# A change to a kernel

A Trainium2 kernel in raw Bass. Each change is traced through the code before it is run; then its result is given, and at the end why.

## The inputs

From the reference program:

~~~python
kernel_name = 'mk_conv_attn_hybrid_d2_conv_nchw256_r2_5ba38e'
~~~

The reference program's inputs, by name, type and shape:

~~~text
x: float32 [2, 128, 32, 32]
L0_conv_wq: float32 [128, 128]
L0_conv_bq: float32 [128]
L0_conv_wk: float32 [128, 128]
L0_conv_bk: float32 [128]
L0_conv_wv: float32 [128, 128]
L0_conv_bv: float32 [128]
L0_conv_gamma: float32 [128]
L0_conv_beta: float32 [128]
L1_attn_Wqkv: float32 [128, 3072]
L1_attn_bqkv: float32 [3072]
L1_attn_W0: float32 [1024, 128]
L1_attn_b0: float32 [128]
L1_ffn_Wr: float32 [128, 8]
L1_ffn_br: float32 [8]
L1_ffn_W1: float32 [8, 128, 256]
L1_ffn_b1: float32 [8, 256]
L1_ffn_W2: float32 [8, 256, 128]
L1_ffn_b2: float32 [8, 128]
L1_ffn_gamma: float32 [128]
L1_ffn_beta: float32 [128]
~~~

## The kernel

This version passes the check below. Parts that the changes do not touch are left out, as marked.

~~~python
from contextlib import ExitStack
import concourse.bass as bass
# ... lines 3 to 8 stand in the diff
AX_X = mybir.AxisListType.X
P = 128
NEG = -1.0e30
BIG = 3.0e38
def build(nc, t):
    x_in, out = t["x"], t["out"]
    B, C, H, W = x_in.shape
    HW = H * W
    N = B * HW
    assert C == P and W == 32 and B == 2
    GN_SIZE = C // 32
    UNROLL = 4
    CONV_ITERS = N // P // UNROLL
    CHUNKS = HW // P
    D = C
    HEADS = t["L1_attn_Wqkv"].shape[1] // (3 * D)
    GROUP_AT = [0]
    for r in range(3):
        GROUP_AT.append(GROUP_AT[-1] + (HW - r + 2) // 3)
    SCORE_SCALE = float(D) ** -0.5
    TILES = HW // P
# ... lines 30 to 34 left out
    def segments(section, image):
        first_row = (2 * section + image) * HW
        pieces = []
        for r in range(3):
            lo, hi = GROUP_AT[r], GROUP_AT[r + 1]
            cuts = [lo] + [c for c in (512,) if lo < c < hi] + [hi]
            for a, b in zip(cuts, cuts[1:]):
                pieces.append((a, b - a, (first_row + r) % 3, (first_row + r) // 3 + a - lo))
        return pieces
    def groups(section, image):
        first_row = (2 * section + image) * HW
        return [(GROUP_AT[r], GROUP_AT[r + 1], (first_row + r) % 3, (first_row + r) // 3) for r in range(3)]
    ctx = ExitStack()
    with ctx:
        def sb(name, shape, dt=F32):
            return ctx.enter_context(nc.sbuf_tensor(name, shape, dt))
        def sem(name):
            return ctx.enter_context(nc.semaphore(name))
        ps = ctx.enter_context(nc.psum_tensor("ps", [P, 8 * 512], F32))
        def bank(n, lo=0, hi=512, rows=P):
            return ps[0:rows, n * 512 + lo:n * 512 + hi]
        def slot(n, lo=0, hi=1024):
            return ps[:, n * 1024 + lo:n * 1024 + hi]
        ident = sb("ident", [P, P])
        ident_b = sb("ident_b", [P, P], BF16)
# ... lines 60 to 62 left out
        head_sel = sb("head_sel", [3 * HEADS, HEADS, P], BF16)
        x = sb("x", [P, N])
        conv_w = sb("conv_w", [P, 3, C])
        conv_wT = sb("conv_wT", [P, 3, C])
# ... lines 67 to 70 left out
        VEC = {n: cols[:, i:i + 1] for i, n in enumerate(
# ... lines 72 to 75 left out
        wqkv = sb("wqkv", [P, 3, D, HEADS])
        bqkv = sb("bqkv", [P, 3, HEADS])
        bqkv_q = sb("bqkv_q", [P, 3, HEADS])
        w0 = sb("w0", [P, HEADS, D])
# ... lines 80 to 85 stand in the diff
        centred, squares = xg, keys
        vtok = sb("vtok", [P, 2, CHUNKS, C])
        conv_o = sb("conv_o", [P, N])
        x1 = sb("x1", [P, N])
        xn = sb("xn", [P, N])
        diagonals = sb("diagonals", [P, N])
        sd = sb("sd", [P, N // P])
# ... lines 93 to 113 stand in the diff
        diag_all = sb("diag_all", [P, HEADS * 2 * TILES])
        nmax_all = sb("nmax_all", [P, HEADS * 2 * TILES])
        sum_all = sb("sum_all", [P, HEADS * 2 * TILES])
# ... lines 117 to 119 left out
        aT = sb("aT", [3 * HEADS, 2, HW], BF16)
        vb = sb("vb", [P, 3, HEADS])
        vb_rest = sb("vb_rest", [P, 3, HEADS])
        vb3 = sb("vb3", [P, 3, 3, 3, HEADS], BF16)
# ... lines 124 to 130 stand in the diff
        mb = sb("mb", [P, 2])
# ... lines 132 to 141 left out
        mask_in = sem("mask_landed")
        conv_w_in, rows_in, wqkv_in, w0_in, ffn_in = (sem(n) for n in (
            "conv_w_landed", "rows_landed", "wqkv_landed", "w0_landed", "ffn_landed"))
        out_sem = sem("out_stored")
        consts, ident_made = sem("consts"), sem("ident_made")
        pool_step, dve_step, act_step = sem("pool_step"), sem("dve_step"), sem("act_step")
        gn_stats, gn_mean, gn_q, gn_var, gn_aff = (sem(n) for n in (
            "gn_stats", "gn_mean", "gn_q", "gn_var", "gn_aff"))
# ... lines 150 to 162 stand in the diff
            "fold_staged", "fold_T_ps", "fold_T_sb", "fold_m_ps", "fold_m_sb"))
        vb_ps, vb_sb, vbT_ps, vbT_sb = (sem(n) for n in ("vb_ps", "vb_sb", "vbT_ps", "vbT_sb"))
        def ln_sems(k):
# ... lines 166 to 173 stand in the diff
        v_staged = [sem(f"v_staged{p}") for p in range(2)]
        v_used = [sem(f"v_used{p}") for p in range(2)]
        ab_ps = [sem(f"ab_ps{b}") for b in range(2)]
        xs_sb = [sem(f"xs_sb{b}") for b in range(2)]
        xs_used = [sem(f"xs_used{b}") for b in range(2)]
        t1_ready, t1_beta = sem("t1_ready"), sem("t1_beta")
        mb_ready, lg_ps, r_in, r_exp = (sem(n) for n in ("mb_ready", "logits_ps", "r_in", "r_exp"))
# ... lines 181 to 186 stand in the diff
            second = [("score", 1, n) for n in range(TILES)]
            if not last:
                second[3:3] = [("next keys", 0, 0), ("next queries", 0, 0)]
            return jobs + second
        PRE = 2
        PER_HEAD = 2 * TILES + 4
        SLOTS = 4
        block = ctx.enter_context(nc.Block())
        @block.sync
        def _(sp):
# ... lines 197 to 203 stand in the diff
                         t["L1_attn_bqkv"].rearrange("(j d h) -> d j h", j=3, h=HEADS)).then_inc(wqkv_in, 16)
            sp.dma_start(w1[:, :, :], t["L1_ffn_W1"].rearrange("e c f -> c e f")).then_inc(ffn_in, 16)
            sp.dma_start(w2[:, :, :, :],
                         t["L1_ffn_W2"].rearrange("e (g f) c -> f e g c", f=P)).then_inc(ffn_in, 16)
            sp.dma_start(wr[:, :], t["L1_ffn_Wr"]).then_inc(ffn_in, 16)
            sp.dma_start(br[:, :], t["L1_ffn_br"].rearrange("(a e) -> a e", a=1)).then_inc(ffn_in, 16)
            of = out.rearrange("b c h w -> c b (h w)")
            for n in range(4):
                sp.wait_ge(out_ready, n + 1)
                b, half = n // 2, n % 2
# ... lines 214 to 217 left out
        def _(pool):
            g = nc.gpsimd
            count = [0]
            def step(inst):
                inst.then_inc(pool_step, 1)
                count[0] += 1
                pool.wait_ge(pool_step, count[0])
# ... lines 225 to 239 left out
            for part in range(3):
                inst = g.affine_select(out=head_sel[:, :, :], in_=head_sel[:, :, :], compare_op=ALU.not_equal,
                                       fill=1.0, base=-part * HEADS, pattern=[[-1, HEADS], [0, P]],
                                       channel_multiplier=1)
                if part < 2:
                    step(inst)
# ... lines 246 to 258 stand in the diff
                    g.tensor_copy(xv[:, b, lo:hi], xn[:, tok:tok + hi - lo]).then_inc(xv_ready, 1)
            def head(h, last):
# ... lines 261 to 284 stand in the diff
                    e = pool.value_load(top_i[0:1, b, k:k + 1], min_val=0, max_val=E - 1)
                    g.tensor_copy(w1s[:, b, k, :], w1[:, bass.ds(e, 1), :].rearrange("p o f -> p (o f)"))\
                        .then_inc(w1_ready, 1)
        @block.scalar
        def _(act):
# ... lines 290 to 301 left out
            a.copy(cols[:, :], bank(1, 0, NROWS)).then_inc(cols_sb, 1)
# ... lines 303 to 305 left out
            a.activation(xg[:, HW:N], x[:, HW:N], ACT.Identity,
                         scale=st[:, 18:19], bias=st[:, 20:21]).then_inc(xg_ready[1], 1)
            act.wait_ge(cols_sb, 1)
            for n in range(4):
# ... lines 310 to 341 stand in the diff
            for n in range(4):
                a.activation(conv_o[:, n * 512:(n + 1) * 512], conv_o[:, n * 512:(n + 1) * 512], ACT.Relu,
                             scale=st[:, 30:31], bias=st[:, 31:32]).then_inc(bn_relu, 1)
# ... lines 345 to 351 left out
                a.activation(sd[:, :], sd[:, :], ACT.Sqrt).then_inc(LN[k]["sqrt"], 1)
# ... lines 353 to 389 stand in the diff
                act.wait_ge(aT_ps, b + 1)
                a.copy(aT[:, b, :], bank(6 + b, rows=3 * HEADS).bitcast(BF16)[:, 0:HW]).then_inc(aT_sb, 1)
# ... lines 392 to 394 left out
            a.activation(x1[:, :], t1[:, :], ACT.Identity, bias=VEC["L1_ffn_beta"]).then_inc(t1_beta, 1)
# ... lines 396 to 402 left out
            for n in range(8):
                b, half, k = n // 4, n // 2 % 2, n % 2
# ... lines 405 to 417 left out
        def _(pe):
# ... lines 419 to 438 left out
            for n in range(2 * CHUNKS):
                last = mm(bank(n // 4, (n % 4) * P, (n % 4 + 1) * P), xg[:, n * P:(n + 1) * P],
                          conv_wT[:, 2, :], start=True, stop=True)
                if n % 4 == 3:
                    last.then_inc(v_ps, 1)
# ... lines 444 to 495 stand in the diff
            pe.wait_ge(vb_sb, 1)
            vbank = bank(7, rows=3 * HEADS).bitcast(BF16)
            for q in range(3):
                for half, js in ((0, (0, 1, 2)),):
                    for j in js:
                        n = 3 * q + j
                        tgt = (vbank if n < 8 else bank(6, rows=3 * HEADS).bitcast(BF16))
# ... lines 503 to 522 left out
            variances(0, 4)
# ... lines 524 to 561 stand in the diff
                    last = nc.tensor.transpose(tgt[:, n * P:(n + 1) * P],
                                               a3[:, b * TILES + n, :, :].rearrange("p a h -> p (a h)"), ident_b[:, :])
                last.then_inc(aT_ps, 1)
            pe.wait_ge(aT_sb, 2)
            for b in range(2):
                opened = set()
                for at, n, j, _ in segments(2, b):
                    for q in range(3):
                        first = at // 512 not in opened
                        opened.add(at // 512)
# ... lines 572 to 594 stand in the diff
            variances(1, 0)
# ... lines 596 to 604 left out
            def hidden(n):
                b, half, k = n // 4, n // 2 % 2, n % 2
# ... lines 607 to 635 left out
        def _(dve):
            v = nc.vector
            count = [0]
            def step(inst):
                inst.then_inc(dve_step, 1)
                count[0] += 1
                dve.wait_ge(dve_step, count[0])
# ... lines 643 to 668 left out
            v.tensor_scalar(xg[:, 0:HW], x[:, 0:HW], st[:, 17:18], st[:, 19:20],
                            ALU.mult, ALU.add).then_inc(xg_ready[0], 1)
            vflat = vtok[:, :, :, :].rearrange("p b n c -> p (b n c)")
# ... lines 672 to 702 stand in the diff
            dve.wait_ge(dve_step, count[0])
            step(v.bn_aggr(st[:, 24:26], bn6[:, :, :]))
            v.tensor_scalar(st[:, 26:27], st[:, 25:26], 1e-5, None, ALU.add).then_inc(bn_eps, 1)
# ... lines 706 to 716 left out
            for part in range(3):
                src = vb if part != 1 else vb_rest
# ... lines 719 to 744 left out
            def scale(k, var_bank, spread_bank, out_to):
# ... lines 746 to 749 left out
                for i in range(N // P):
                    inst = v.tensor_scalar(diagonals[:, i * P:(i + 1) * P], ident[:, :], sd[:, i:i + 1], None,
                                           ALU.mult)
                    if i % 4 == 3:
                        inst.then_inc(LN[k]["diag"], 1)
                for c in range(4):
                    dve.wait_ge(LN[k]["spread"], c + 1)
                    v.tensor_tensor(out_to[:, c * 512:(c + 1) * 512], centred[:, c * 512:(c + 1) * 512],
                                    bank(spread_bank + c), ALU.mult).then_inc(LN[k]["out"], 1)
# ... lines 759 to 790 stand in the diff
            def by_tile(tile):
# ... lines 792 to 797 left out
# ... lines 798 to 809 stand in the diff
                    lo, hi = GROUP_AT[r], GROUP_AT[r + 1]
                    v.scalar_tensor_tensor(t1[:, b * HW + r:(b + 1) * HW:3], slot(b, lo, hi), VEC["L1_attn_b0"],
# ... lines 812 to 897 left out
def kernel(**inputs):
# ... lines 899 to 904 left out
    for name in _INS:
        a = np.ascontiguousarray(inputs[name])
        arrays[f"in_{name}"] = a
        tensors[name] = nc.dram_tensor(f"in_{name}", a.shape, mybir.dt.from_np(a.dtype), kind="ExternalInput").ap()
    tensors["out"] = nc.dram_tensor("out_0", inputs["x"].shape, F32, kind="ExternalOutput").ap()
    _, _, h, w = inputs["x"].shape
    pair = np.arange(h * w * 49)
    row = pair // 49 // w + pair % 49 // 7 - 3
    col = pair // 49 % w + pair % 49 % 7 - 3
# ... lines 914 to 917 left out
    tensors["neighbours"] = nc.dram_tensor("neighbours", mask.shape, BF16, kind="ExternalInput").ap()
# ... lines 919 to 921 left out
~~~

## The check

Each version is built for the chip and then run in the instruction-level simulator with its race detector on. The run must end, and the outputs must be finite and agree with the reference within bounds. A version can fail by a data race, a semaphore race, a deadlock, NaN or inf, wrong values, a read of memory that it has not written, or a refusal by the build. The simulator fills memory that was never written with NaN and refuses most reads of bytes that still belong to an earlier tile.

## Change 1, to the kernel above

~~~diff
--- before.py
+++ after.py
@@ -3,6 +3,7 @@
 from concourse import mybir
 F32 = mybir.dt.float32
 BF16 = mybir.dt.bfloat16
+F32R = mybir.dt.float32r
 U32 = mybir.dt.uint32
 ALU = mybir.AluOpType
 ACT = mybir.ActivationFunctionType
@@ -80,6 +81,7 @@
         w1 = sb("w1", [P, E, FF])
         w2 = sb("w2", [P, E, FC, D])
         wr = sb("wr", [P, E])
+        score_scale = sb("score_scale", [P, 1])
         br = sb("br", [1, E])
         xg = sb("xg", [P, N])
         keys = sb("keys", [P, N])
@@ -93,21 +95,23 @@
         st = sb("st", [P, 64])
         bn6 = sb("bn6", [P, 4, 6])
         conv_q = sb("conv_q", [P, UNROLL, P])
-        scratch = sb("scratch", [P, 2, UNROLL * HW])
-        probs, probsT = (scratch[:, i, :].rearrange("p (u k) -> p u k", u=UNROLL) for i in range(2))
-        late = scratch[:, :, :].rearrange("p a k -> p (a k)")
+        with ExitStack() as early:
+            probs = early.enter_context(nc.sbuf_tensor("probs", [P, UNROLL, HW], F32))
+            probsT = early.enter_context(nc.sbuf_tensor("probsT", [P, UNROLL, HW], F32))
+        with ExitStack() as middle:
+            kT_hi, kT_lo, qT_hi, qT_lo = (
+                middle.enter_context(nc.sbuf_tensor(n, [P, 2, HW], F32R)) for n in ("kT_hi", "kT_lo", "qT_hi", "qT_lo"))
+        late_buf = sb("late", [P, 4 * N])
+        late = late_buf[:, :]
         negmax = sb("negmax", [P, UNROLL])
         maxima = sb("maxima", [P, UNROLL])
         psums = sb("psums", [P, UNROLL])
         precip = sb("precip", [P, UNROLL])
         otok = sb("otok", [P, UNROLL, C])
-        w_head = sb("w_head", [P, 3, D])
+        w_head = sb("w_head", [P, 2, 3, D])
         w_headT = sb("w_headT", [P, 3, D])
         fold = sb("fold", [P, HEADS, 3, D])
-        kq = sb("kq", [P, 2, 2, HW])
-        kT, qT = kq[:, 0, :, :], kq[:, 1, :, :]
-        neighbours = kq[:, :, :, :].rearrange("p a b n -> p (a b n)").bitcast(BF16)\
-            .rearrange("p (i k) -> p i k", k=HW)
+        neighbours = sb("neighbours_sb", [P, TILES, HW], BF16)
         exps = sb("exps", [P, 2, HW], BF16)
         diag_junk = sb("diag_junk", [P, P])
         diag8 = sb("diag8", [P, 2, TILES])
@@ -124,7 +128,7 @@
         vbT = sb("vbT", [3 * HEADS, 3, 3, P], BF16)
         xv = sb("xv", [P, 2, HW])
         xs = late[:, 3 * N:4 * N].rearrange("p (b n) -> p b n", b=2)
-        fold_h = sb("fold_h", [P, 2, 3, D])
+        fold_h = w_head
         sel_h = sb("sel_h", [3 * HEADS, 2, P], BF16)
         xs_flat = xs[:, :, :].rearrange("p b n -> p (b n)")
         t1 = late[:, 0:N]
@@ -150,13 +154,10 @@
         xg_ready = [sem(f"xg_ready{b}") for b in range(2)]
         wT_ps, wT_sb, cols_ps, cols_sb = (sem(n) for n in ("wT_ps", "wT_sb", "cols_ps", "cols_sb"))
         k_ps, k_sb, v_ps, v_sb = (sem(n) for n in ("k_ps", "k_sb", "v_ps", "v_sb"))
-        def per_tile(name):
-            return [sem(f"{name}{u}") for u in range(UNROLL)]
         cq_ps, cq_sb, cs_ps, cg_sb, cm_sb, ce_sb, ct_ps, ct_sb, co_ps, co_sb, cx_ps, cr_sb = (
             sem(n) for n in ("cq_ps", "cq_sb", "cs_ps", "cg_sb", "cm_sb", "ce_sb",
                              "ct_ps", "ct_sb", "co_ps", "co_sb", "cx_ps", "cr_sb"))
-        cx_sb = per_tile("cx_sb")
-        cmax_sb = sem("cmax_sb")
+        cx_sb, cmax_sb = sem("cx_sb"), sem("cmax_sb")
         gn_eps, gn_root, bn_eps, bn_root = (sem(n) for n in ("gn_eps", "gn_root", "bn_eps", "bn_root"))
         bn_aff, bn_relu, x1_ready = sem("bn_aff"), sem("bn_relu"), sem("x1_ready")
         f_stage, f_T_ps, f_T_sb, f_m_ps, f_m_sb = (sem(n) for n in (
@@ -166,8 +167,9 @@
             return {n: sem(f"ln{k}_{n}") for n in (
                 "mean", "centred", "square", "var", "eps", "sqrt", "diag", "spread", "out")}
         LN = [ln_sems(k) for k in range(3)]
-        staged, job_ps, job_done, tile_maxed, diag_full, diag_saved = (sem(n) for n in (
-            "w_head_staged", "job_ps", "job_done", "tile_maxed", "diag_full", "diag_saved"))
+        hi_ready, split_done = sem("hi_ready"), sem("split_done")
+        staged, job_ps, exp_done, tile_maxed, diag_full, diag_saved = (sem(n) for n in (
+            "w_head_staged", "job_ps", "exp_done", "tile_maxed", "diag_full", "diag_saved"))
         bq_ready = sem("bq_ready")
         a_exp, a_sum, a3_ready, aT_ps, aT_sb = (sem(n) for n in ("a_exp", "a_sum", "a3_ready", "aT_ps", "aT_sb"))
         xv_ready = sem("xv_ready")
@@ -181,6 +183,27 @@
         idx_ready, w1_ready, w2_ready = sem("idx_ready"), sem("w1_ready"), sem("w2_ready")
         h_ps, h_sb, y_ps, u_ready = (sem(n) for n in ("h_ps", "h_sb", "y_ps", "u_ready"))
         out_ready = sem("out_ready")
+        def conv_tile(it, u, lag):
+            v = (u - lag) % UNROLL
+            start = (u - lag) // UNROLL * UNROLL
+            if isinstance(it, int):
+                n = it * UNROLL + start + v
+                return (n, v) if 0 <= n < N // P else None
+            return it * UNROLL + (start + v), v
+        def conv_row(it, u, lag):
+            return it * (UNROLL // 2) + ((u - lag) // UNROLL * (UNROLL // 2) + (u - lag) % UNROLL // 2)
+        def at_row(it, u, lag, size):
+            row = conv_row(it, u, lag)
+            return slice(row * size, (row + 1) * size) if isinstance(it, int) else bass.ds(row * size, size)
+        def in_loop(eng, first, end, body, *tail):
+            for i in range(first):
+                body(i)
+            with eng.Fori(first, end) as i:
+                body(i)
+            for i in tail:
+                body(i)
+        def at_head(h):
+            return slice(h, h + 1) if isinstance(h, int) else bass.ds(h, 1)
         def head_jobs(last):
             jobs = [("score", 0, n) for n in range(TILES)]
             jobs[3:3] = [("keys", 1, 0), ("queries", 1, 0)]
@@ -197,7 +220,7 @@
             xf = x_in.rearrange("b c h w -> c b (h w)")
             for b in range(2):
                 sp.dma_start(x[:, b * HW:(b + 1) * HW], xf[:, b, :]).then_inc(x_in_sem[b], 16)
-            sp.dma_start(neighbours, t["neighbours"].rearrange("(i p) k -> p i k", p=P)).then_inc(mask_in, 16)
+            sp.dma_start(neighbours[:, :, :], t["neighbours"].rearrange("(i p) k -> p i k", p=P)).then_inc(mask_in, 16)
             sp.dma_start(wqkv[:, :, :, :],
                          t["L1_attn_Wqkv"].rearrange("c (j d h) -> c j d h", j=3, h=HEADS)).then_inc(wqkv_in, 16)
             sp.dma_start(bqkv[:, :, :],
@@ -246,13 +269,21 @@
                 else:
                     inst.then_inc(consts, 1)
             pool.wait_ge(wqkv_in, 32)
-            with pool.Fori(0, HEADS) as h:
-                pool.wait_ge(f_T_ps, h)
-                g.tensor_copy(w_head[:, :, :], wqkv[:, :, :, bass.ds(h, 1)].rearrange("p j d o -> p j (d o)"))\
+            def stage_fold(h):
+                if not (isinstance(h, int) and h == 0):
+                    pool.wait_ge(f_T_ps, h)
+                g.tensor_copy(w_head[:, 0, :, :], wqkv[:, :, :, at_head(h)].rearrange("p j d o -> p j (d o)"))\
                     .then_inc(f_stage, 1)
+            in_loop(pool, 1, HEADS, stage_fold)
+            step(g.memset(score_scale[:, :], SCORE_SCALE))
             g.tensor_scalar(bqkv_q[:, :, :], bqkv[:, :, :], SCORE_SCALE, None, ALU.mult).then_inc(bq_ready, 1)
             pool.wait_ge(f_T_ps, HEADS)
-            g.tensor_copy(w_head[:, :, :], wqkv[:, :, :, 0]).then_inc(staged, 1)
+            def stage(h):
+                src = wqkv[:, :, :, at_head(h)].rearrange("p j d o -> p j (d o)")
+                g.tensor_copy(w_head[:, 0, :, :], src).then_inc(staged, 1)
+                g.tensor_tensor(w_head[:, 1, :, :], src, score_scale[:, 0:1].broadcast_to([P, 3 * D])
+                                .rearrange("p (j d) -> p j d", j=3), ALU.mult).then_inc(staged, 1)
+            stage(0)
             pool.wait_ge(LN[0]["out"], 4)
             for b in range(2):
                 for lo, hi, _, tok in groups(2, b):
@@ -261,24 +292,24 @@
                 for b in range(2):
                     if b == 0 and not last:
                         pool.wait_ge(job_ps, PRE + h * PER_HEAD + 5)
-                        g.tensor_copy(w_head[:, :, :], wqkv[:, :, :, bass.ds(h + 1, 1)]
-                                      .rearrange("p j d o -> p j (d o)")).then_inc(staged, 1)
+                        stage(h + 1)
                     pool.wait_ge(diag_full, h * 2 + b + 1)
                     if last:
                         dst = diag_all[:, (2 * h + b) * TILES:(2 * h + b + 1) * TILES]
                     else:
                         dst = diag_all[:, bass.ds(h * (2 * TILES) + b * TILES, TILES)]
                     g.tensor_copy(dst, diag8[:, b, :]).then_inc(diag_saved, 1)
-            with pool.Fori(0, HEADS - 1) as h:
-                head(h, False)
-            head(HEADS - 1, True)
-            with pool.Fori(0, HEADS // 2) as h2:
+            in_loop(pool, 1, HEADS - 1, lambda h: head(h, isinstance(h, int) and h == HEADS - 1), HEADS - 1)
+            def stage_values(h2):
                 for p in range(2):
-                    pool.wait_ge(v_used[p], h2)
-                    g.tensor_copy(fold_h[:, p, :, :], fold[:, bass.ds(h2 * 2 + p, 1), :, :]
+                    if not (isinstance(h2, int) and h2 == 0):
+                        pool.wait_ge(v_used[p], h2)
+                    pair = h2 * 2 + p
+                    g.tensor_copy(sel_h[:, p, :], head_sel[:, at_head(pair), :].rearrange("p o m -> p (o m)"))\
+                        .then_inc(v_staged[p], 1)
+                    g.tensor_copy(fold_h[:, p, :, :], fold[:, at_head(pair), :, :]
                                   .rearrange("p o j d -> p (o j) d")).then_inc(v_staged[p], 1)
-                    g.tensor_copy(sel_h[:, p, :], head_sel[:, bass.ds(h2 * 2 + p, 1), :]
-                                  .rearrange("p o m -> p (o m)")).then_inc(v_staged[p], 1)
+            in_loop(pool, 1, HEADS // 2, stage_values)
             pool.wait_ge(idx_ready, 2)
             for b in range(2):
                 for k in range(TOPK):
@@ -310,32 +341,38 @@
                 act.wait_ge(k_ps, n + 1)
                 a.activation(keys[:, n * 512:(n + 1) * 512], bank(4 + n), ACT.Identity,
                              bias=VEC["L0_conv_bk"]).then_inc(k_sb, 1)
-            with act.Fori(0, CONV_ITERS) as it:
+            def conv_step(it):
                 for u in range(UNROLL):
-                    act.wait_ge(cq_ps, it * UNROLL + (u + 1))
-                    a.activation(conv_q[:, u, :], slot(u, 0, P), ACT.Identity,
-                                 bias=VEC["L0_conv_bq"]).then_inc(cq_sb, 1)
-                for u in range(UNROLL):
-                    act.wait_ge(cm_sb, it * UNROLL + (u + 1))
-                    act.wait_ge(cr_sb, it * UNROLL)
-                    a.activation(probs[:, u, :], probs[:, u, :], ACT.Exp, bias=negmax[:, u:u + 1],
-                                 accum_out=psums[:, u:u + 1]).then_inc(ce_sb, 1)
-                for u in range(UNROLL):
-                    act.wait_ge(ct_ps, it * UNROLL + (u + 1))
-                    act.wait_ge(co_ps, it * UNROLL)
-                    a.copy(probsT[:, u, :], slot(u)).then_inc(ct_sb, 1)
-                for u in range(UNROLL):
-                    act.wait_ge(cx_ps, it * UNROLL + (u + 1))
-                    at = (u // 2) * HW + (u % 2) * P
-                    a.activation(conv_o[:, bass.ds(it * (2 * P) + at, P)], slot(u, 0, P), ACT.Identity,
-                                 bias=VEC["L0_conv_bv"]).then_inc(cx_sb[u], 1)
-            with act.Fori(0, HEADS) as h:
+                    exponentiate(it, u)
+                    if conv_tile(it, u, 4):
+                        n, v = conv_tile(it, u, 4)
+                        act.wait_ge(cx_ps, n + 1)
+                        a.activation(conv_o2[:, v % 2, at_row(it, u, 4, P)], slot(v, 0, P), ACT.Identity,
+                                     bias=VEC["L0_conv_bv"]).then_inc(cx_sb, 1)
+                    if conv_tile(it, u, 2):
+                        n, v = conv_tile(it, u, 2)
+                        act.wait_ge(ct_ps, n + 1)
+                        a.copy(probsT[:, v, :], slot(v)).then_inc(ct_sb, 1)
+                    if conv_tile(it, u, 0):
+                        n, v = conv_tile(it, u, 0)
+                        act.wait_ge(cq_ps, n + 1)
+                        a.activation(conv_q[:, v, :], slot(v, 0, P), ACT.Identity,
+                                     bias=VEC["L0_conv_bq"]).then_inc(cq_sb, 1)
+            def exponentiate(it, u):
+                if conv_tile(it, u, 2):
+                    n, v = conv_tile(it, u, 2)
+                    act.wait_ge(cm_sb, n + 1)
+                    a.activation(probs[:, v, :], probs[:, v, :], ACT.Exp, bias=negmax[:, v:v + 1],
+                                 accum_out=psums[:, v:v + 1]).then_inc(ce_sb, 1)
+            conv_o2 = conv_o[:, :].rearrange("p (b n) -> p b n", b=2)
+            in_loop(act, 1, CONV_ITERS, conv_step, CONV_ITERS)
+            def fold_head(h):
                 act.wait_ge(f_T_ps, h + 1)
-                act.wait_ge(f_m_ps, h)
                 a.copy(w_headT[:, :, :], bank(4, 0, 3 * D).rearrange("p (j d) -> p j d", j=3)).then_inc(f_T_sb, 1)
                 act.wait_ge(f_m_ps, h + 1)
-                a.copy(fold[:, bass.ds(h, 1), :, :].rearrange("p o j d -> p (o j) d"),
+                a.copy(fold[:, at_head(h), :, :].rearrange("p o j d -> p (o j) d"),
                        bank(5, 0, 3 * D).rearrange("p (j d) -> p j d", j=3)).then_inc(f_m_sb, 1)
+            in_loop(act, 1, HEADS, fold_head)
             act.wait_ge(bn_eps, 1)
             a.activation(st[:, 26:27], st[:, 26:27], ACT.Sqrt).then_inc(bn_root, 1)
             act.wait_ge(bn_aff, 1)
@@ -353,37 +390,33 @@
             squares_of(0)
             root(0)
             act.wait_ge(bq_ready, 1)
-            def project(kind, b, h, static):
+            def evacuate(kind, b, h, s):
                 section = 1 if "keys" in kind else 0
-                dst, bias, scale = (kT, bqkv, 1.0) if section else (qT, bqkv_q, SCORE_SCALE)
-                return section, dst, bias, scale
-            def evacuate(kind, b, h, s):
-                section, dst, bias, scale = project(kind, b, h, isinstance(h, int))
-                for i, (lo, hi, j, _) in enumerate(groups(section, b)):
-                    bb = bias[:, j, h:h + 1] if isinstance(h, int) else bias[:, j, bass.ds(h, 1)]
-                    inst = a.activation(dst[:, b, lo:hi], slot(s, lo, hi), ACT.Identity, scale=scale, bias=bb)
-                inst.then_inc(job_done, 1)
+                dst, bias = (kT_hi, bqkv) if section else (qT_hi, bqkv_q)
+                for lo, hi, j, _ in groups(section, b):
+                    a.activation(dst[:, b, lo:hi], slot(s, lo, hi), ACT.Identity, bias=bias[:, j, at_head(h)])\
+                        .then_inc(hi_ready, 1)
             for g, kind in enumerate(("keys", "queries")):
                 act.wait_ge(job_ps, g + 1)
                 evacuate(kind, 0, 0, g)
-            def head(h, last):
+            def head(h):
+                last = isinstance(h, int) and h == HEADS - 1
                 scores = 0
                 for n, (kind, b, tile) in enumerate(head_jobs(last)):
                     s = (PRE + n) % SLOTS
                     if kind == "score":
                         col = h * (2 * TILES) + scores
-                        at = slice(col, col + 1) if isinstance(h, int) else bass.ds(col, 1)
+                        at = at_head(col)
                         scores += 1
                         act.wait_ge(tile_maxed, h * (4 * TILES) + 2 * scores)
-                        act.wait_ge(job_done, h * PER_HEAD + PRE + n - 1)
-                        a.activation(exps[:, n % 2, :], slot(s), ACT.Exp, bias=nmax_all[:, at],
-                                     accum_out=sum_all[:, at]).then_inc(job_done, 1)
+                        if not (isinstance(h, int) and h == 0 and scores <= 2):
+                            act.wait_ge(exp_done, h * (2 * TILES) + scores - 2)
+                        a.activation(exps[:, scores % 2, :], slot(s), ACT.Exp, bias=nmax_all[:, at],
+                                     accum_out=sum_all[:, at]).then_inc(exp_done, 1)
                     else:
                         act.wait_ge(job_ps, PRE + h * PER_HEAD + n + 1)
                         evacuate(kind, b, h + 1 if "next" in kind else h, s)
-            with act.Fori(0, HEADS - 1) as h:
-                head(h, False)
-            head(HEADS - 1, True)
+            in_loop(act, 1, HEADS - 1, head, HEADS - 1)
             act.wait_ge(a_sum, 1)
             a.activation(a_all[:, :], a_rest[:, :], ACT.Exp).then_inc(a_exp, 1)
             for b in range(2):
@@ -444,52 +477,61 @@
             pe.wait_ge(k_sb, 4)
             pe.wait_ge(v_sb, 4)
             pe.wait_ge(mask_in, 16)
-            with pe.Fori(0, CONV_ITERS) as it:
+            def conv_step(it):
                 for u in range(UNROLL):
-                    pe.wait_ge(cx_sb[u], it)
-                    at = (u // 2) * HW + (u % 2) * P
-                    mm(slot(u, 0, P), conv_wT[:, 0, :], xg[:, bass.ds(it * (2 * P) + at, P)],
-                       start=True, stop=True).then_inc(cq_ps, 1)
-                for u in range(UNROLL):
-                    pe.wait_ge(cq_sb, it * UNROLL + (u + 1))
-                    for half in range(2):
-                        lo, hi = half * 512, (half + 1) * 512
-                        mm(slot(u, lo, hi), conv_q[:, u, :], keys[:, (u // 2) * HW + lo:(u // 2) * HW + hi],
-                           start=True, stop=False)
-                        last = mm(slot(u, lo, hi), ident_b[:, :],
-                                  neighbours[:, bass.ds(it * 2 + u % 2, 1), lo:hi].rearrange("p o k -> p (o k)"),
-                                  start=False, stop=True)
-                    last.then_inc(cs_ps, 1)
-                for u in range(UNROLL):
-                    pe.wait_ge(ce_sb, it * UNROLL + (u + 1))
-                    for k in range(CHUNKS):
-                        last = nc.tensor.transpose(slot(u, k * P, (k + 1) * P), probs[:, u, k * P:(k + 1) * P],
-                                                   ident[:, :])
-                    last.then_inc(ct_ps, 1)
-                for u in range(UNROLL):
-                    pe.wait_ge(ct_sb, it * UNROLL + (u + 1))
-                    for k in range(CHUNKS):
-                        last = mm(slot(u, 0, P), probsT[:, u, k * P:(k + 1) * P], vtok[:, u // 2, k, :],
-                                  start=(k == 0), stop=(k == CHUNKS - 1))
-                    last.then_inc(co_ps, 1)
-                for u in range(UNROLL):
-                    pe.wait_ge(co_sb, it * UNROLL + (u + 1))
-                    nc.tensor.transpose(slot(u, 0, P), otok[:, u, :], ident[:, :]).then_inc(cx_ps, 1)
-            for u in range(UNROLL):
-                pe.wait_ge(cx_sb[u], CONV_ITERS)
+                    if conv_tile(it, u, 1):
+                        n, v = conv_tile(it, u, 1)
+                        pe.wait_ge(cq_sb, n + 1)
+                        row = at_head(conv_row(it, u, 1))
+                        for half in range(2):
+                            lo, hi = half * 512, (half + 1) * 512
+                            mm(slot(v, lo, hi), conv_q[:, v, :], keys[:, (v % 2) * HW + lo:(v % 2) * HW + hi],
+                               start=True, stop=False)
+                            last = mm(slot(v, lo, hi), ident_b[:, :],
+                                      neighbours[:, row, lo:hi].rearrange("p o k -> p (o k)"),
+                                      start=False, stop=True)
+                        last.then_inc(cs_ps, 1)
+                    if conv_tile(it, u, 4):
+                        n, v = conv_tile(it, u, 4)
+                        pe.wait_ge(co_sb, n + 1)
+                        nc.tensor.transpose(slot(v, 0, P), otok[:, v, :], ident[:, :]).then_inc(cx_ps, 1)
+                    if conv_tile(it, u, 2):
+                        n, v = conv_tile(it, u, 2)
+                        pe.wait_ge(ce_sb, n + 1)
+                        for k in range(CHUNKS):
+                            last = nc.tensor.transpose(slot(v, k * P, (k + 1) * P), probs[:, v, k * P:(k + 1) * P],
+                                                       ident[:, :])
+                        last.then_inc(ct_ps, 1)
+                    if conv_tile(it, u, 0):
+                        n, v = conv_tile(it, u, 0)
+                        if conv_tile(it, u, 4):
+                            pe.wait_ge(cx_sb, conv_tile(it, u, 4)[0] + 1)
+                        mm(slot(v, 0, P), conv_wT[:, 0, :], xg2[:, v % 2, at_row(it, u, 0, P)],
+                           start=True, stop=True).then_inc(cq_ps, 1)
+                    if conv_tile(it, u, 3):
+                        n, v = conv_tile(it, u, 3)
+                        pe.wait_ge(ct_sb, n + 1)
+                        for k in range(CHUNKS):
+                            last = mm(slot(v, 0, P), probsT[:, v, k * P:(k + 1) * P], vtok[:, v % 2, k, :],
+                                      start=(k == 0), stop=(k == CHUNKS - 1))
+                        last.then_inc(co_ps, 1)
+            xg2 = xg[:, :].rearrange("p (b n) -> p b n", b=2)
+            in_loop(pe, 1, CONV_ITERS, conv_step, CONV_ITERS)
+            pe.wait_ge(cx_sb, N // P)
             pe.wait_ge(w0_in, 16)
-            with pe.Fori(0, HEADS) as h:
+            def fold_head(h):
                 pe.wait_ge(f_stage, h + 1)
-                pe.wait_ge(f_T_sb, h)
                 for j in range(3):
-                    last = nc.tensor.transpose(bank(4, j * D, (j + 1) * D), w_head[:, j, :], ident[:, :])
+                    last = nc.tensor.transpose(bank(4, j * D, (j + 1) * D), w_head[:, 0, j, :], ident[:, :])
                 last.then_inc(f_T_ps, 1)
                 pe.wait_ge(f_T_sb, h + 1)
-                pe.wait_ge(f_m_sb, h)
+                if not (isinstance(h, int) and h == 0):
+                    pe.wait_ge(f_m_sb, h)
                 for j in range(3):
                     last = mm(bank(5, j * D, (j + 1) * D), w_headT[:, j, :],
-                              w0[:, bass.ds(h, 1), :].rearrange("p o c -> p (o c)"), start=True, stop=True)
+                              w0[:, at_head(h), :].rearrange("p o c -> p (o c)"), start=True, stop=True)
                 last.then_inc(f_m_ps, 1)
+            in_loop(pe, 1, HEADS, fold_head)
             for h in range(HEADS):
                 last = mm(bank(6, 3 * h, 3 * h + 3), w0[:, h, :], bqkv[:, :, h], start=True, stop=True)
             last.then_inc(vb_ps, 1)
@@ -524,38 +566,45 @@
             spread(0, 0)
             pe.wait_ge(vbT_sb, 2)
             pe.wait_ge(LN[0]["out"], 4)
-            pe.wait_ge(staged, 1)
+            pe.wait_ge(staged, 2)
             def project(kind, b, s):
                 section = 1 if "keys" in kind else 0
                 for at, n, j, tok in segments(section, b):
-                    last = mm(slot(s, at, at + n), w_head[:, j, :], xn[:, tok:tok + n], start=True, stop=True)
+                    last = mm(slot(s, at, at + n), w_head[:, 1 - section, j, :], xn[:, tok:tok + n], start=True, stop=True)
                 last.then_inc(job_ps, 1)
             project("keys", 0, 0)
             project("queries", 0, 1)
-            def head(h, last_head):
+            def head(h):
+                zeroth, last_head = (isinstance(h, int) and h == k for k in (0, HEADS - 1))
+                scores = 0
+                order = head_jobs(False)
                 for n, (kind, b, tile) in enumerate(head_jobs(last_head)):
                     g = PRE + n
-                    if isinstance(h, int) or g >= SLOTS:
-                        pe.wait_ge(job_done, h * PER_HEAD + g - SLOTS + 1)
-                    else:
-                        pe.wait_ge(job_done, h * PER_HEAD)
+                    before = n - SLOTS
+                    if order[before][0] == "score" and not (zeroth and before < 0):
+                        pe.wait_ge(exp_done, h * (2 * TILES) + sum(o[0] == "score" for o in order[:before + 1])
+                                   if before >= 0 else
+                                   h * (2 * TILES) - sum(o[0] == "score" for o in order[before:]) + 1)
+                    elif before >= 0:
+                        pe.wait_ge(split_done, h * 4 + PRE + sum(o[0] != "score" for o in order[:before + 1]))
                     if kind == "score":
                         if tile == 0:
-                            pe.wait_ge(job_done, h * PER_HEAD + (PRE if b == 0 else PRE + 5))
+                            pe.wait_ge(split_done, h * 4 + PRE + 2 * b)
+                        rows_ = slice(tile * P, (tile + 1) * P)
                         for half in range(2):
-                            last = mm(slot(g % SLOTS, half * 512, (half + 1) * 512),
-                                      kT[:, b, tile * P:(tile + 1) * P], qT[:, b, half * 512:(half + 1) * 512],
-                                      start=True, stop=True)
+                            cols_ = slice(half * 512, (half + 1) * 512)
+                            tgt = slot(g % SLOTS, half * 512, (half + 1) * 512)
+                            mm(tgt, kT_hi[:, b, rows_], qT_hi[:, b, cols_], start=True, stop=False)
+                            mm(tgt, kT_hi[:, b, rows_], qT_lo[:, b, cols_], start=False, stop=False)
+                            last = mm(tgt, kT_lo[:, b, rows_], qT_hi[:, b, cols_], start=False, stop=True)
                         last.then_inc(job_ps, 1)
                     else:
                         if kind == "next keys":
-                            pe.wait_ge(staged, h + 2)
+                            pe.wait_ge(staged, h * 2 + 4)
                         project(kind, b, g % SLOTS)
-            with pe.Fori(0, HEADS - 1) as h:
-                head(h, False)
-            head(HEADS - 1, True)
+            in_loop(pe, 1, HEADS - 1, head, HEADS - 1)
             pe.wait_ge(a3_ready, 3)
-            pe.wait_ge(job_done, PRE + HEADS * PER_HEAD - 2)
+            pe.wait_ge(exp_done, HEADS * 2 * TILES)
             for b in range(2):
                 tgt = bank(6 + b, rows=3 * HEADS).bitcast(BF16)
                 for n in range(TILES):
@@ -572,23 +621,33 @@
                         mm(slot(b, at, at + n), vbT[:, j, q, :], aT[:, b, at:at + n], start=first, stop=False,
                            skip_group_check=True)
             pe.wait_ge(xv_ready, 6)
-            with pe.Fori(0, HEADS // 2) as h2:
+            def broadcast(h, p, b):
+                if not (isinstance(h, int) and h == 0):
+                    pe.wait_ge(xs_sb[b], h)
+                for half in range(2):
+                    last = mm(slot(2 + b, half * 512, (half + 1) * 512), sel_h[:, p, :],
+                              aT[:, b, half * 512:(half + 1) * 512], start=True, stop=True)
+                last.then_inc(ab_ps[b], 1)
+            def value_products(h, p, b):
+                pe.wait_ge(xs_sb[b], h + 1)
+                for at, n, j, _ in segments(2, b):
+                    last = mm(slot(b, at, at + n), fold_h[:, p, j, :], xs[:, b, at:at + n],
+                              start=False, stop=False, skip_group_check=True)
+                last.then_inc(xs_used[b], 1)
+            def values(h2):
                 for p in range(2):
-                    pe.wait_ge(v_staged[p], 2 * h2 + 2)
-                    for b in range(2):
-                        pe.wait_ge(xs_sb[b], 2 * h2 + p)
-                        for half in range(2):
-                            last = mm(slot(2 + b, half * 512, (half + 1) * 512), sel_h[:, p, :],
-                                      aT[:, b, half * 512:(half + 1) * 512], start=True, stop=True)
-                        last.then_inc(ab_ps[b], 1)
-                    for b in range(2):
-                        pe.wait_ge(xs_sb[b], 2 * h2 + p + 1)
-                        for at, n, j, _ in segments(2, b):
-                            last = mm(slot(b, at, at + n), fold_h[:, p, j, :], xs[:, b, at:at + n],
-                                      start=False, stop=False, skip_group_check=True)
-                        last.then_inc(xs_used[b], 1)
-                    last = mm(bank(4, 0, 2), ident[:, :], ident[:, 0:2], start=True, stop=True)
-                    last.then_inc(v_used[p], 1)
+                    h = h2 * 2 + p
+                    pe.wait_ge(v_staged[p], h2 * 2 + 2)
+                    broadcast(h, p, 0)
+                    if not (isinstance(h, int) and h == 0):
+                        value_products(h - 1, 1 - p, 1)
+                        v_free(1 - p)
+                    broadcast(h, p, 1)
+                    value_products(h, p, 0)
+            def v_free(p):
+                mm(bank(4, 0, 2), ident[:, :], ident[:, 0:2], start=True, stop=True).then_inc(v_used[p], 1)
+            in_loop(pe, 1, HEADS // 2, values)
+            value_products(HEADS - 1, 1, 1)
             for c in range(4):
                 pe.wait_ge(t1_ready, 3 if c < 2 else 6)
                 channel_means(1, c, t1, "mean", 4 + c)
@@ -672,31 +731,31 @@
             for n in range(4):
                 dve.wait_ge(v_ps, n + 1)
                 v.tensor_copy(vflat[:, n * 512:(n + 1) * 512], bank(n)).then_inc(v_sb, 1)
-            with dve.Fori(0, CONV_ITERS) as it:
+            def conv_step(it):
                 for u in range(UNROLL):
-                    dve.wait_ge(cs_ps, it * UNROLL + (u + 1))
-                    dve.wait_ge(ct_ps, it * UNROLL)
-                    v.tensor_scalar(probs[:, u, :], slot(u), 0.0, NEG, ALU.is_equal, ALU.mult)\
-                        .then_inc(cg_sb, 1)
-                    dve.wait_ge(v_sb, 4)
-                    dve.wait_ge(ce_sb, it * UNROLL)
-                    dve.wait_ge(cg_sb, it * UNROLL + (u + 1))
-                    v.tensor_tensor_reduce(out=probs[:, u, :], in0=slot(u), in1=probs[:, u, :],
-                                           scale=1.0, scalar=-BIG, op0=ALU.add, op1=ALU.max,
-                                           accum_out=maxima[:, u:u + 1]).then_inc(cmax_sb, 1)
-                    dve.wait_ge(cmax_sb, it * UNROLL + (u + 1))
-                    v.tensor_scalar(negmax[:, u:u + 1], maxima[:, u:u + 1], -1.0, None, ALU.mult)\
-                        .then_inc(cm_sb, 1)
-                for u in range(UNROLL):
-                    dve.wait_ge(ce_sb, it * UNROLL + (u + 1))
-                    v.reciprocal(precip[:, u:u + 1], psums[:, u:u + 1]).then_inc(cr_sb, 1)
-                for u in range(UNROLL):
-                    dve.wait_ge(co_ps, it * UNROLL + (u + 1))
-                    dve.wait_ge(cr_sb, it * UNROLL + (u + 1))
-                    v.tensor_scalar(otok[:, u, :], slot(u, 0, P), precip[:, u:u + 1], None, ALU.mult)\
-                        .then_inc(co_sb, 1)
-            for u in range(UNROLL):
-                dve.wait_ge(cx_sb[u], CONV_ITERS)
+                    if conv_tile(it, u, 1):
+                        n, w = conv_tile(it, u, 1)
+                        dve.wait_ge(cs_ps, n + 1)
+                        v.tensor_scalar(probs[:, w, :], slot(w), 0.0, NEG, ALU.is_equal, ALU.mult)\
+                            .then_inc(cg_sb, 1)
+                        dve.wait_ge(v_sb, 4)
+                        dve.wait_ge(cg_sb, n + 1)
+                        v.tensor_tensor_reduce(out=probs[:, w, :], in0=slot(w), in1=probs[:, w, :],
+                                               scale=1.0, scalar=-BIG, op0=ALU.add, op1=ALU.max,
+                                               accum_out=maxima[:, w:w + 1]).then_inc(cmax_sb, 1)
+                        dve.wait_ge(cmax_sb, n + 1)
+                        v.tensor_scalar(negmax[:, w:w + 1], maxima[:, w:w + 1], -1.0, None, ALU.mult)\
+                            .then_inc(cm_sb, 1)
+                    if conv_tile(it, u, 3):
+                        n, w = conv_tile(it, u, 3)
+                        dve.wait_ge(ce_sb, n + 1)
+                        v.reciprocal(precip[:, w:w + 1], psums[:, w:w + 1]).then_inc(cr_sb, 1)
+                        dve.wait_ge(co_ps, n + 1)
+                        dve.wait_ge(cr_sb, n + 1)
+                        v.tensor_scalar(otok[:, w, :], slot(w, 0, P), precip[:, w:w + 1], None, ALU.mult)\
+                            .then_inc(co_sb, 1)
+            in_loop(dve, 1, CONV_ITERS, conv_step, CONV_ITERS)
+            dve.wait_ge(cx_sb, N // P)
             for n in range(4):
                 v.bn_stats(bn6[:, n, :], conv_o[:, n * 512:(n + 1) * 512]).then_inc(dve_step, 1)
             count[0] += 4
@@ -759,32 +818,49 @@
             for c in range(4):
                 centre(0, c, x1, c)
             scale(0, 4, 0, xn)
-            def head(h, last):
-                scores = 0
-                for n, (kind, b, tile) in enumerate(head_jobs(last)):
-                    if kind != "score":
-                        continue
+            def remainder(kind, b, h, s, count_):
+                section = 1 if "keys" in kind else 0
+                hi_, lo_, bias = (kT_hi, kT_lo, bqkv) if section else (qT_hi, qT_lo, bqkv_q)
+                dve.wait_ge(hi_ready, count_ * 3 + 3)
+                for lo, hi, j, _ in groups(section, b):
+                    inst = v.scalar_tensor_tensor(lo_[:, b, lo:hi], slot(s, lo, hi), bias[:, j, at_head(h)],
+                                                  hi_[:, b, lo:hi].bitcast(F32), ALU.add, ALU.subtract)
+                inst.then_inc(split_done, 1)
+            for g, kind in enumerate(("keys", "queries")):
+                remainder(kind, 0, 0, g, g)
+            def head(h):
+                zeroth, last = (isinstance(h, int) and h == k for k in (0, HEADS - 1))
+                jobs = head_jobs(last)
+                order = [n for n in range(len(jobs)) if jobs[n][0] == "score"]
+                done_after = {2: 3, 5: 4, 12: 13, 15: 14}
+                scores = projected = 0
+                for n in order:
+                    kind, b, tile = jobs[n]
                     s = (PRE + n) % SLOTS
                     col = h * (2 * TILES) + scores
-                    at = slice(col, col + 1) if isinstance(h, int) else bass.ds(col, 1)
                     scores += 1
                     dve.wait_ge(job_ps, PRE + h * PER_HEAD + n + 1)
-                    v.tensor_reduce(nmax_all[:, at], slot(s), AX_X, ALU.max, negate=True).then_inc(tile_maxed, 1)
-                    if tile == 0:
+                    v.tensor_reduce(nmax_all[:, at_head(col)], slot(s), AX_X, ALU.max, negate=True)\
+                        .then_inc(tile_maxed, 1)
+                    if tile == 0 and not zeroth:
                         dve.wait_ge(diag_saved, h * 2)
-                    dve.wait_ge(tile_maxed, h * (4 * TILES) + 2 * scores - 2)
+                    if not (zeroth and n == 0):
+                        dve.wait_ge(tile_maxed, h * (4 * TILES) + 2 * scores - 2)
                     v.tensor_tensor_reduce(out=diag_junk[:, :], in0=slot(s, tile * P, (tile + 1) * P),
                                            in1=ident[:, :], scale=1.0, scalar=0.0, op0=ALU.mult, op1=ALU.add,
                                            accum_out=diag8[:, b, tile:tile + 1]).then_inc(tile_maxed, 1)
                     if tile == TILES - 1:
                         dve.wait_ge(tile_maxed, h * (4 * TILES) + 2 * scores)
                         v.tensor_copy(st[:, 42:43], st[:, 30:31]).then_inc(diag_full, 1)
-            with dve.Fori(0, HEADS - 1) as h:
-                head(h, False)
-            head(HEADS - 1, True)
+                    if n in done_after and done_after[n] < len(jobs) and jobs[done_after[n]][0] != "score":
+                        m = done_after[n]
+                        remainder(jobs[m][0], jobs[m][1], h + 1 if "next" in jobs[m][0] else h,
+                                  (PRE + m) % SLOTS, h * 4 + PRE + projected)
+                        projected += 1
+            in_loop(dve, 1, HEADS - 1, head, HEADS - 1)
             dve.wait_ge(diag_saved, 2 * HEADS)
             v.tensor_tensor(a_rest[:, :], diag_all[:, :], nmax_all[:, :], ALU.add).then_inc(a_sum, 1)
-            dve.wait_ge(job_done, PRE + HEADS * PER_HEAD - 2)
+            dve.wait_ge(exp_done, HEADS * 2 * TILES)
             step(v.reciprocal(sum_all[:, :], sum_all[:, :]))
             dve.wait_ge(a_exp, 1)
             step(v.tensor_tensor(a_all[:, :], a_all[:, :], sum_all[:, :], ALU.mult))
@@ -798,12 +874,13 @@
             step(v.tensor_tensor(by_tile(a_all), by_tile(a_rest), a3[:, :, 1, :], ALU.subtract))
             v.tensor_copy(a3[:, :, 2, :], by_tile(a_all)).then_inc(a3_ready, 1)
             dve.wait_ge(xv_ready, 6)
-            with dve.Fori(0, HEADS // 2) as h2:
-                for p in range(2):
-                    for b in range(2):
-                        dve.wait_ge(ab_ps[b], 2 * h2 + p + 1)
-                        dve.wait_ge(xs_used[b], 2 * h2 + p)
-                        v.tensor_tensor(xs[:, b, :], xv[:, b, :], slot(2 + b), ALU.mult).then_inc(xs_sb[b], 1)
+            def scale_tokens(h):
+                for b in range(2):
+                    dve.wait_ge(ab_ps[b], h + 1)
+                    if not (isinstance(h, int) and h == 0):
+                        dve.wait_ge(xs_used[b], h)
+                    v.tensor_tensor(xs[:, b, :], xv[:, b, :], slot(2 + b), ALU.mult).then_inc(xs_sb[b], 1)
+            in_loop(dve, 1, HEADS, scale_tokens)
             for b in range(2):
                 dve.wait_ge(xs_used[b], HEADS)
                 for r in range(3):
~~~

### Trace

1. The diff, hunk by hunk:
 - It adds `F32R` and `score_scale` [128,1].
 - It replaces `scratch` by three sets of tensors, the first two on stacks that close in turn: `probs`/`probsT`, then `kT_hi`, `kT_lo`, `qT_hi`, `qT_lo`, then `late_buf`.
 - `w_head` gains a dimension of 2, `neighbours` gets its own buffer, and `fold_h = w_head`.
 - `cx_sb` becomes one semaphore. `job_done` splits into `exp_done`, `hi_ready` and `split_done`.
 - Helpers `conv_tile`, `conv_row`, `at_row`, `in_loop` and `at_head` appear.
 - Pool: `stage_fold`, `stage` with two increments, `stage_values`.
 - Act: skewed `conv_step`, `fold_head`, `evacuate` into hi tensors, `head`.
 - PE: skewed `conv_step`, `fold_head`, three-product scores, `values` with skewed products, `v_free`.
 - DVE: skewed `conv_step`, `remainder`, `head`, `scale_tokens`.

2. Space per partition. `probs` + `probsT` = 2·16384 B. The four split tensors = 4·8192 B. `late_buf` = 4·2048·4 = 32768 B. With each stack closed before the next, all three can share one 32 KiB region, the size of the old `scratch`. `kq` (16 KiB) goes and `neighbours` (8·1024·2 = 16 KiB) comes. `w_head` grows 1536 B and the separate `fold_h` frees 3072 B. There is no growth beyond 4 B.

3. Does the aliasing collide in time? The first hi write needs `job_ps`, which PE raises after `pe.wait_ge(cx_sb, N // P)`, so the conv users of `probs` are over. `xs` (over `qT_lo`) is written by DVE only after `dve.wait_ge(exp_done, HEADS * 2 * TILES)`, when every score product has been consumed. That closes for the printed users of `late`.

4. Conv, `CONV_ITERS` = 2048/128/4 = 4: body(0), loop 1..3, tail 4. At it=0,u=0 only lag 0 is live: n=0, v=0. At it=0,u=1, PE does the scores of n=0 after `cq_sb` 1, then the query of n=1. At it=1,u=0 PE does scores n=3, transpose-out n=0, probability transpose n=2, then the query of n=4 after `cx_sb` ≥ 1, then the output of n=1. Act in that step does exp 2, `cx` 0, `probsT` copy 2, `conv_q` 4. Each PE wait names an Act item placed earlier in Act's step or in an earlier step. The tail at it=4,u=3 gives lag 4 n=15, and n=16 is dropped by the bound. There is no cycle.

5. Conv reuse: may DVE write `probs[v]` of n=4 while PE still transposes n=0? `cs_ps` ≥ 5 comes from a matmul after that transpose on PE, and the Trainium skill's TensorE page says matmuls complete in program order. `conv_q[0]` for n=4 is written after `cq_ps` 5, which lies after the scores of n=0. Rows and images agree: v%2 chooses the image in `xg2`, `keys`, `vtok` and `conv_o2`, and v//2 chooses the row.

6. Fold: Act dropped `f_m_ps >= h`, but its preceding trip ended on that same wait, `f_m_ps >= h`. PE dropped `f_T_sb >= h`, likewise covered by the trip before. `stage(0)` follows `f_T_ps >= HEADS`, so `w_head` is free. `score_scale` is written through `step`, which waits before the read.

7. Heads. Pool raises `staged` to 2, then to 2h+4 after `stage(h + 1)`, and PE waits 2, then `h * 2 + 4`. Keys use index `1 - section` = 0 (unscaled), queries index 1 (scaled), with biases to match. `stage(h+1)` waits `job_ps` for jobs 0..4, the last readers of head h's weights.

8. Slot reuse: zeroth head, job 2 uses slot 0, which held the first keys projection. Its `exp_done` wait is skipped. Is slot 0 free? Job 0 has tile 0 and waited `split_done` ≥ 2, so both projections are evacuated. For head 1, job 0 waits `exp_done` ≥ 16−4+1 = 13, which is score position 16, the right predecessor. Job 7 waits `split_done` ≥ 4h+3. DVE raises it after score job 2, so there is no cycle. Job 8 waits 4h+4, raised after DVE's job 5, which PE issues earlier. Jobs 17 and 18 behave the same with 13 and 14.

9. `fold_h = w_head`: is the first `stage_values` write ordered after the last projection? Pool has first waited `diag_full` of the last head, image 1, which follows scores that need both projections. That is ordered. `v_staged[p]` reaches 2 per trip. Pool trip 1, p=0 needs `v_used[0]` ≥ 1, raised by PE in trip 0, p=1; p=1 needs `v_used[1]` ≥ 1, raised in trip 1, p=0. There is no deadlock.

10. Addresses in the value phase: `slot(2 + b)` with b=0 is columns 2048..3071 of `ps`, banks 4 and 5. `v_free` writes `mm(bank(4, 0, 2), ident[:, :], ident[:, 0:2], start=True, stop=True)`, columns 2048..2049. These are bytes of the b=0 broadcast. In the old order this dummy came after `pe.wait_ge(xs_sb[b], ...+1)` for both images, so DVE had finished reading slot 2.

11. New order by hand. h=0: broadcast b=0, broadcast b=1, wait `xs_sb[0]` ≥ 1, products b=0 raise `xs_used[0]` to 1. h=1: `broadcast(1, 1, 0)` waits `xs_sb[0]` ≥ 1, rewrites banks 4 and 5 and raises `ab_ps[0]` to 2. Then `value_products(0, 0, 1)` waits `xs_sb[1]` ≥ 1, then `v_free(0)` overwrites columns 2048..2049.

12. Is DVE's read of head 1 held until then, or finished before it? `scale_tokens(1)`, b=0 waits `ab_ps[0]` ≥ 2 and `xs_used[0]` ≥ 1. Both can be met before the dummy. PE's only relevant wait before the dummy is `xs_sb[1]` ≥ 1, DVE's preceding instruction. PE waits `xs_sb[0]` ≥ 2 first in `value_products(h, p, 0)`, after `v_free`. So DVE's read of slot 2 and PE's write to bank 4 have no edge either way.

13. Consequence: the same bank and quadrants are touched by TensorE and VectorE at once, and the same two columns overlap. If the dummy lands first, tokens 0 and 1 of image 0 take identity columns in place of attention weights. The pattern repeats for h=1..HEADS−1, first in the static trip h2=0, p=1.

14. Remaining place: hi reads through `bitcast(F32)` wait `hi_ready` 3·count+3, matching three increments per projection. The lo tensors are written under the names PE reads.

15. Weighing: no earlier phase shows a fault in the printed lines. The unordered pair in step 12 exists on every schedule, so the race detector should report it in the value phase; wrong values would follow only on some timings. Forecast: a data race on PSUM bank 4 between `v_free` and DVE's multiply from `slot(2)`.

Verdict before the run: it fails with a data race (chance of passing: 4 in 100).

### Result

The version deadlocked.

~~~text
DeadlockException: Deadlock detected!
simulate(): machine quiescent with 28 timeline(s) still parked — deadlock:
  core 0 I-179: parked on SemWait { wait: SyncWait { sync_type: semaphore, id: 192, ant_name: Some("diag_full"), wait_mode: sem_ge_imm, wait_value: Some(16), wait_reg: None }, receive_overhead_ns: 35 }
  core 0 I-1855: parked on SemWait { wait: SyncWait { sync_type: semaphore, id: 187, ant_name: Some("split_done"), wait_mode: sem_ge_imm, wait_value: Some(33), wait_reg: None }, receive_overhead_ns: 29 }
[cut]
~~~

## Trying a fix

Two waits are shown: Pool on `diag_full` ≥ 16, and PE on `split_done` ≥ 33. Pool's is `h * 2 + b + 1` at h=7, b=1, so `HEADS` is 8. `split_done` gets 2 + 7·4 + 2 = 32 increments: the last head has no "next" jobs. PE nevertheless looks up every predecessor in `order = head_jobs(False)`. At h=7, n=17, `before` is 13: "next keys" there, but a score in `head_jobs(True)`. PE waits for 28+2+3 = 33, job 17 never issues, and `diag_full` stays at 15. The repair must classify predecessors inside the head by its own list, keeping the full list for negative `before`, which names the previous head. That gives `exp_done` ≥ 112+12 = 124. Separately, steps 10 to 13 hold: `v_free` must follow the `xs_sb[0]` wait of the current head.

~~~diff
--- before.py
+++ after.py
@@ -578,8 +578,8 @@
                 zeroth, last_head = (isinstance(h, int) and h == k for k in (0, HEADS - 1))
                 scores = 0
-                order = head_jobs(False)
                 for n, (kind, b, tile) in enumerate(head_jobs(last_head)):
                     g = PRE + n
                     before = n - SLOTS
+                    order = head_jobs(last_head and before >= 0)
                     if order[before][0] == "score" and not (zeroth and before < 0):
                         pe.wait_ge(exp_done, h * (2 * TILES) + sum(o[0] == "score" for o in order[:before + 1])
@@ -642,7 +642,8 @@
                     if not (isinstance(h, int) and h == 0):
                         value_products(h - 1, 1 - p, 1)
-                        v_free(1 - p)
                     broadcast(h, p, 1)
                     value_products(h, p, 0)
+                    if not (isinstance(h, int) and h == 0):
+                        v_free(1 - p)
             def v_free(p):
                 mm(bank(4, 0, 2), ident[:, :], ident[:, 0:2], start=True, stop=True).then_inc(v_used[p], 1)
~~~

Score position 12 of the last head lies before job 17, so `exp_done` reaches 124 without it and frees its slot. The dummy now follows `xs_sb[0]` ≥ h+1, so DVE has read `slot(2)`. Pool's `v_used[0]` still rises in trip 0 and `v_used[1]` in trip 1, before PE needs the restaged operands, so no cycle arises. No space is added. The remaining risk is a fault in the value phase or later, which the deadlock kept from running. Chance of passing: 80 in 100.

The patched version passed the check.

The run confirms that the head loop ends and the value phase completes; the patched version was not run on a chip. The patch cures the fault. The `v_free` hunk was not tested alone, so no run proves it was needed. It keeps the skewed order, but `v_used` now rises after `value_products(h, p, 0)`, so Pool restages only after those products. Pool could instead wait on `xs_used[1]`, with no dummy in bank 4.

## Why change 1 failed

The rule comes from the code's arithmetic: a wait above the total of its increments never ends. Before the change one `job_done` counted jobs of every kind, so the short list needed no lookup. The Trainium skill's page on debugging hangs names unsatisfiable semaphore waits, so a chip would hang too (not run). Its PSUM page gives the second rule: TensorE and VectorE accesses to one bank and quadrant must be ordered.

The trace in hindsight. Step 8 went wrong. "Jobs 17 and 18 behave the same with 13 and 14" holds for the heads before the last, but the last trip, head 7, was never worked. The printed `if not last:` in `head_jobs`, beside `order = head_jobs(False)`, shows that the two lists part there. Adding up all increments of `split_done` would have shown the hang.

Step 9 then took the last `diag_full` as reachable, and its "There is no deadlock" looked only at `v_staged` and `v_used`. Step 15's "no earlier phase shows a fault" is false, and so is its forecast of a reported data race: the run deadlocked in the last head, before the value phase.

The race of steps 10 to 13 follows from the code, but no run showed it: the first stopped before the value phase, and the patched version no longer has it. Step 13 names the wrong tokens, though: columns 0 and 1 of `slot(2)` both lie in group `r` = 0, which the stride of 3 in `t1` sends to output tokens 0 and 3 of image 0.

Step 4 says too much with "Each PE wait names an Act item": `co_sb` is raised by DVE. PE waits there for tile n at lag 4, and DVE raises it at lag 3, one step earlier, so the conv loop still has no cycle.

To carry over. When a peeled last trip uses a shorter job list, compute its slot-reuse waits on its own jobs with that list and those on the previous trip's jobs with the previous trip's list, and compare every wait value with the total of increments the semaphore ever receives.
